# A change to a kernel

A Trainium2 kernel in raw Bass. Each change is traced through the code before it is run; then its result is given, and at the end why.

## The inputs

The reference program's inputs, by name, type and shape:

~~~text
L0_attn_x: float32 [4, 512, 128]
L0_attn_Wq: float32 [128, 128]
L0_attn_Wk: float32 [128, 128]
L0_attn_Wv: float32 [128, 128]
L0_attn_Wo: float32 [128, 128]
L0_ffn_router_w: float32 [128, 8]
L0_ffn_w1: float32 [8, 128, 128]
L0_ffn_w2: float32 [8, 128, 128]
L0_ffn_shared_gate_up: float32 [128, 256]
L0_ffn_shared_down: float32 [128, 128]
L0_ffn_shared_gate_w: float32 [128, 1]
~~~

## The kernel

This version passes the check below. Parts that the changes do not touch are left out, as marked.

~~~python
import concourse.bass as bass
from concourse import mybir
from contextlib import ExitStack
def macaron_block(nc: bass.Bass, x, w1, w2, gate_up, down, router, wq, wk, wv, wo,
                  q_const, k_const, least, causal, ident, ident_b, out):
    f32, f32r, bf16 = mybir.dt.float32, mybir.dt.float32r, mybir.dt.bfloat16
    i32 = mybir.dt.int32
    ALU, ACT, AX = mybir.AluOpType, mybir.ActivationFunctionType, mybir.AxisListType
    P = 128
    B, S, D = x.shape
    E, _, F = w1.shape
    NT = S // P
    H, HD = 16, D // 16
    NP = H // 2
    GH = 4
    NG = H // GH
    C = E + 1
    PARTS = 3
    PROD = 6 * HD
    ROWS_S, ROWS_T = PROD + 6, PROD + 9
    VW = 32
    RW = 10
    EPS = 1e-5
    SPAN = P * (NT * (NT + 1) // 2)
    WID = [S - P * kt for kt in range(NT)]
    ctx = ExitStack()
    with ctx:
        def sb(name, shape, dt=f32):
            return ctx.enter_context(nc.sbuf_tensor(name, shape, dt))
        def sem(name):
            return ctx.enter_context(nc.semaphore(name))
        NW = E * F + 2 * F + 3 * D
# ... lines 33 to 35 left out
        w2_sb = sb("w2_sb", [P, C, D])
        wo_sb = sb("wo_sb", [P, D])
        id_f, id_b = sb("id_f", [P, P]), sb("id_b", [P, P], bf16)
        least_lead = sb("least_lead", [P, E, E])
        causal_sb, masked_s = sb("causal_sb", [P, S]), sb("masked_s", [P, 4, S])
        X = sb("X", [P, B * NT, D])
        stats, mv, rstd = sb("stats", [P, NT, 6]), sb("mv", [P, NT, 2]), sb("rstd", [P, NT])
        vhalf, inverse_root = sb("vhalf", [P, NT]), sb("inverse_root", [P, NT])
        XN = sb("XN", [P, 2, NT, D])
        XH, XL = sb("XH", [P, 3, S], f32r), sb("XL", [P, 3, S], f32r)
# ... lines 46 to 57 left out
        QA = [sb(f"QA{i}", [P, NP, S], bf16) for i in range(2)]
        KA = [sb(f"KA{i}", [P, NP, S], bf16) for i in range(2)]
        VA = [sb(f"VA{i}", [P, NT, H, VW]) for i in range(2)]
        smax = sb("smax", [P, 2, GH, NT])
        smax_rest = sb("smax_rest", [P, GH, NT])
        smax3 = sb("smax3", [P, NT, GH, PARTS], bf16)
        smaxT = sb("smaxT", [GH * PARTS, 2, S], bf16)
        probs = [sb(f"probs{i}", [P, GH, SPAN]) for i in range(2)]
        OT = sb("OT", [P, S])
        rden = sb("rden", [P, NT, GH])
        AO = sb("AO", [P, NT, D])
        AT = sb("AT", [P, S])
        scratch = nc.dram_tensor("qk_scratch", [2, B, P, 6, S], bf16, kind="Internal").ap()
        banks = [ctx.enter_context(nc.psum_tensor(f"bank{i}", [P, S], f32)) for i in range(8)]
        Y_BANK, M0, M1 = banks[3:6], banks[6], banks[7]
        T_BANK, O_BANK, MISC = [banks[3], banks[4], banks[1]], banks[5], banks[6]
        ld_x = [sem(f"ld_x{b}") for b in range(B)]
        ld_w = [sem(f"ld_weights{k}") for k in range(5)]
        ld_mask, ld_c, ld_cf, ld_w2, ld_ac = sem("ld_mask"), sem("ld_c"), sem("ld_cf"), sem("ld_w2"), sem("ld_ac")
        w_high, w_split = sem("w_high"), sem("w_split")
        va_set = sem("va_set")
        mv_ready, root_ready = sem("mv_ready"), sem("root_ready")
        xn_ready, xt_ready, xh_ready, xl_ready = sem("xn_ready"), sem("xt_ready"), sem("xh_ready"), sem("xl_ready")
        lg_ready, shift_ready, ex_ready = sem("lg_ready"), sem("shift_ready"), sem("ex_ready")
        sm_ready, lead_ready, above_ready = sem("sm_ready"), sem("lead_ready"), sem("above_ready")
        coef_ready = sem("coef_ready")
        h_ready, act_ready, up_used = sem("h_ready"), sem("act_ready"), sem("up_used")
        y_ready, y_used = sem("y_ready"), sem("y_used")
        side_scaled, side_added, x_ffn3 = sem("side_scaled"), sem("side_added"), sem("x_ffn3")
        qk_ready, qk_high, qk_sub = sem("qk_ready"), sem("qk_high"), sem("qk_sub")
        mid_qk, parts_ready = sem("mid_qk"), sem("parts_ready")
        v_ready, v_sb = sem("v_ready"), sem("v_sb")
        scr_q, scr_k = sem("scr_q"), sem("scr_k")
        rows_ready = [[sem(f"rows_ready{i}_{g}") for g in range(NG)] for i in range(2)]
        aot_ready, at_sb, wo_ready, x_att = sem("aot_ready"), sem("at_sb"), sem("wo_ready"), sem("x_att")
        s_ready, s_used = sem("s_ready"), sem("s_used")
        nm3_ready, nmt_ready, nmt_sb = sem("nm3_ready"), sem("nmt_ready"), sem("nmt_sb")
        nm_rows = [sem("nm_rows0"), sem("nm_rows1")]
        t_ready, exp_done, masked = sem("t_ready"), sem("exp_done"), sem("masked")
        pv_ready, ot_sb, ott_ready, ott_used = sem("pv_ready"), sem("ot_sb"), sem("ott_ready"), sem("ott_used")
        stored = sem("stored")
        dve_chain, pool_chain = sem("dve_chain"), sem("pool_chain")
        block = ctx.enter_context(nc.Block())
        HID = E + 2
        LATER = (((0, 2), None), ((1, 0), (0, 3)), (None, (1, 1)), (None, (1, 2))), \
                (((2, 2), None), ((2, 3), None), (None, None), (None, None))
        XN_STEP = {2: 1}
        CUTS = ((0, 2 * F), (2 * F, 6 * F), (6 * F, (E + 2) * F), ((E + 2) * F, NW))
        NU = 10
        ORDER = ((0, 0), (0, 1), (0, 2), (1, 0), (0, 3), (1, 1), (1, 2), (1, 3), (2, 0), (2, 1), (2, 2), (2, 3))
        def ln_index(kind, b):
            return ORDER.index((kind, b))
        EARLY = 2 * NU
        EARLY_STEPS = {(2, 7): 1, (2, 8): 2, (3, 0): 2, (3, 1): 2, (3, 2): 1, (3, 3): 2, (3, 4): 2, (3, 5): 2,
                       (3, 6): 2, (3, 7): 2, (3, 8): 2}
        SIDE = tuple(C * (B - 1) + n for n in (1, 3, 5, 7))
        def y_count(i):
            return i - sum(s < i for s in SIDE)
        def score_bank(u):
            return banks[(2, 7)[u % 2]] if u < EARLY else banks[(2, 7, 0)[(u - EARLY) % 3]]
        def early_scores(j, n):
            first = sum(EARLY_STEPS[k] for k in EARLY_STEPS if k < (j, n))
            return [divmod(u, NU) for u in range(first, first + EARLY_STEPS.get((j, n), 0))]
        def h_slot(i):
            return i % (2 if B - 2 <= i // HID < B else 3)
        def h_previous(i):
            return max((k for k in range(max(0, i - 4), i) if h_slot(k) == h_slot(i)), default=None)
        def score_units(g):
            heads = [GH * g + k for k in (1, 0, 3, 2)]
            return ([[(0, h, 3)] for h in heads] + [[(3 * P, h, 0), (0, h, 2)] for h in heads]
                    + [[(0, h, 1), (2 * P, h + 2, 1)] for h in heads[:2]])
        def prob_units(g):
            heads = range(GH * g, GH * g + GH)
            return ([[(0, h, 0)] for h in heads] + [[(0, h, 3), (P, h, 1)] for h in heads]
                    + [[(0, h, 2), (2 * P, h + 2, 2)] for h in heads[:2]])
        POS = {0: 0, 3: 512, 1: 640, 2: 1024}
        NGT = B * NG
        STEPS = range(0, NGT + 1)
        QK_SCALE = (float(HD) ** -0.5, 1.0)
        XT_AT, VALUES_AT = {0: 2, 5: 3}, {4: 2, 8: 3}
        def projected_at(n, phase):
            return XT_AT.get(n + 1 - phase)
        OUT_SLOT = 7
        VALUE_SLOTS = ((0, 2), (1, 9))
        LAST_LN = 3
        XT_TAIL = ((NGT - 2, 4), (NGT - 1, 3))
        def batch_done(n):
            b, rest = divmod(n - 5, NG)
            return b if rest == 0 and 0 <= b < B else None
        @block.sync
        def _(sp):
            for t in (0, 1):
                sp.dma_start(X[:, t, :], x[0, t * P:(t + 1) * P, :]).then_inc(ld_x[0], 16)
            sp.dma_start(w_raw[:, 0:2 * F].rearrange("p (e f) -> p e f", f=F),
                         w1[0:2].rearrange("e d f -> d e f")).then_inc(ld_w[1], 16)
            sp.dma_start(w_raw[:, 2 * F:6 * F].rearrange("p (e f) -> p e f", f=F),
                         w1[2:6].rearrange("e d f -> d e f")).then_inc(ld_w[2], 16)
            sp.dma_start(w2_sb[:, 0:E, :], w2.rearrange("e f d -> f e d")).then_inc(ld_w2, 16)
            sp.dma_start(w_raw[:, 6 * F:E * F].rearrange("p (e f) -> p e f", f=F),
                         w1[6:E].rearrange("e d f -> d e f")).then_inc(ld_w[3], 16)
            sp.dma_start(w_raw[:, E * F:(E + 2) * F], gate_up).then_inc(ld_w[3], 16)
            sp.dma_start(w2_sb[:, E, :], down).then_inc(ld_w2, 16)
            for b in range(1, B):
                sp.dma_start(X[:, b * NT:(b + 1) * NT, :], x[b].rearrange("(t p) d -> p t d", p=P)).then_inc(ld_x[b], 16)
            for i, w in enumerate((wq, wk, wv)):
                sp.dma_start(w_raw[:, (E + 2) * F + i * D:(E + 2) * F + (i + 1) * D], w).then_inc(ld_w[4], 16)
            sp.dma_start(id_b[:, :], ident_b).then_inc(ld_ac, 16)
            sp.dma_start(wo_sb[:, :], wo).then_inc(ld_ac, 16)
            sp.dma_start(causal_sb[:, :], causal).then_inc(ld_mask, 16)
            for i in range(2):
                for par in range(2):
                    sp.dma_start(QA[i][64 * par + PROD:64 * par + PROD + 6, :, :], q_const[par]).then_inc(ld_ac, 16)
                    sp.dma_start(KA[i][64 * par + PROD:64 * par + PROD + 9, :, :], k_const[par]).then_inc(ld_ac, 16)
            def write_parts(b, i):
                sp.wait_ge(parts_ready, 2 * b + i + 1)
                part, dst = qk_parts[:, b % 2, i], scratch[i, b]
                if i == 0:
                    sp.dma_start(dst[:, 0:3, :], part[:, 0, :].unsqueeze(1).broadcast_to([P, 3, S])).then_inc(scr_q, 16)
                    sp.dma_start(dst[:, 3:5, :], part[:, 1, :].unsqueeze(1).broadcast_to([P, 2, S])).then_inc(scr_q, 16)
                    sp.dma_start(dst[:, 5, :], part[:, 2, :]).then_inc(scr_q, 16)
                else:
                    sp.dma_start(dst[:, 0:3, :], part[:, 0:3, :]).then_inc(scr_k, 16)
                    sp.dma_start(dst[:, 3:5, :], part[:, 0:2, :]).then_inc(scr_k, 16)
                    sp.dma_start(dst[:, 5, :], part[:, 0, :]).then_inc(scr_k, 16)
            def read_rows(G):
                b, g = divmod(G, NG)
                if b >= 2:
                    sp.wait_ge(t_ready, NU * (G - 2 * NG + 1))
                pairs = slice(GH // 2 * g, GH // 2 * (g + 1))
                for i, (scr, to) in enumerate(((scr_q, QA), (scr_k, KA))):
                    sp.wait_ge(scr, 48 * (b + 1))
                    rows = scratch[i, b].rearrange("(pair par d) s n -> par d s pair n", par=2, d=HD)
                    for par in range(2):
                        sp.dma_start(to[b % 2][64 * par:64 * par + PROD, pairs, :],
                                     rows[par][:, :, pairs, :].rearrange("d s pair n -> (d s) pair n")).then_inc(rows_ready[b % 2][g], 16)
            def maximum_rows(G):
                b, g = divmod(G, NG)
                sp.wait_ge(nmt_sb, G + 1)
                for hh in range(GH):
                    h = GH * g + hh
                    sp.dma_start(QA[b % 2][64 * (h % 2) + ROWS_S:64 * (h % 2) + ROWS_T, h // 2, :],
                                 smaxT[PARTS * hh:PARTS * (hh + 1), G % 2, :]).then_inc(nm_rows[G % 2], 16)
            write_parts(0, 0)
            write_parts(0, 1)
            for G in range(NG):
                read_rows(G)
            write_parts(1, 0)
            maximum_rows(0)
            write_parts(1, 1)
            for n in STEPS:
                if 0 <= n + 1 < NGT:
                    maximum_rows(n + 1)
                if n + NG < NGT:
                    read_rows(n + NG)
                if (b := projected_at(n, 2)) is not None:
                    write_parts(b, 0)
                if (b := projected_at(n, 3)) is not None:
                    write_parts(b, 1)
            for b in range(B):
                sp.wait_ge(y_used, y_count(C * (B + b + 1)))
                sp.dma_start(out[b].rearrange("(t p) d -> p t d", p=P), X[:, b * NT:(b + 1) * NT, :]).then_inc(stored, 16)
            sp.wait_ge(stored, 16 * B)
        @block.gpsimd
        def _(pool):
            count = [0]
            def link(ins):
                count[0] += 1
                ins.then_inc(pool_chain, 1)
                pool.wait_ge(pool_chain, count[0])
            def inverse_deviation():
                link(nc.gpsimd.tensor_scalar(vhalf[:, :], mv[:, :, 1], EPS, None, ALU.add))
                return nc.gpsimd.tensor_tensor(rstd[:, :], vhalf[:, :], inverse_root[:, :], ALU.pow)
            def layer_norm(n, b):
                pool.wait_ge(mv_ready, n + 1)
                link(inverse_deviation())
                if n >= 2:
                    pool.wait_ge(xt_ready, n - 1)
                link(nc.gpsimd.tensor_tensor(XN[:, n % 2], X[:, b * NT:(b + 1) * NT, :],
                                             mv[:, :, 0:1].broadcast_to([P, NT, D]), ALU.subtract))
                nc.gpsimd.tensor_tensor(XN[:, n % 2], XN[:, n % 2], rstd[:, :].unsqueeze(2).broadcast_to([P, NT, D]),
                                        ALU.mult).then_inc(xn_ready, 1)
            def route(j):
                pool.wait_ge(sm_ready, j + 1)
                other = ex[:, :, :].unsqueeze(2).broadcast_to([P, NT, E, E])
                own = ex[:, :, :].unsqueeze(3).broadcast_to([P, NT, E, E])
                nc.gpsimd.tensor_tensor(lead[:, :, :, :], other, own, ALU.subtract).then_inc(lead_ready, 1)
                pool.wait_ge(above_ready, j)
                half = E // 2
# ... lines 246 to 251 left out
                if j >= 2:
                    pool.wait_ge(y_used, y_count(C * (j - 1)))
                if j - 2 == B - 1:
                    pool.wait_ge(side_scaled, len(SIDE))
# ... lines 256 to 258 left out
            def add_side(k):
                pool.wait_ge(side_scaled, k + 1)
                if k >= 2:
                    pool.wait_ge(side_added, k - 1)
                nc.gpsimd.tensor_tensor(side[:, 0], side[:, 0], side[:, 1 + (k - 1) % 2], ALU.add).then_inc(side_added, 1)
            def finish_ffn3():
                pool.wait_ge(side_added, len(SIDE) - 1)
                pool.wait_ge(y_used, y_count(C * B))
                xt = X[:, (B - 1) * NT:B * NT, :]
                nc.gpsimd.tensor_tensor(xt, xt, side[:, 0], ALU.add).then_inc(x_ffn3, 1)
            def ffn(kind):
                for b in range(B):
                    before, after = LATER[kind][b]
                    if kind == 0 and b == 2:
                        low_qk(0, 0)
                        low_qk(0, 1)
                    if before:
                        layer_norm(ln_index(*before), before[1])
                    if kind == 0 and b == B - 1:
                        split_smax(0)
                        low_qk(1, 0)
                        add_side(1)
                        low_qk(1, 1)
                        add_side(2)
                    if b + 1 < B:
                        route(B * kind + b + 1)
                    if after:
                        layer_norm(ln_index(*after), after[1])
                    if kind == 0 and b == B - 1:
                        add_side(3)
                        split_smax(1)
                        finish_ffn3()
# ... lines 291 to 298 left out
            def low_qk(b, i):
                pool.wait_ge(mid_qk, 2 * b + i + 1)
                nc.gpsimd.tensor_tensor(qk_parts[:, b % 2, i, 2, :], qk_rest[:, i, :], qk_parts[:, b % 2, i, 1, :],
                                        ALU.subtract).then_inc(parts_ready, 1)
            def split_smax(G):
                pool.wait_ge(s_used, NU * (G + 1))
                if G >= 1:
                    pool.wait_ge(nmt_ready, G)
                m = smax[:, G % 2].rearrange("p h t -> p t h")
                r = smax_rest[:, :, :].rearrange("p h t -> p t h")
                link(nc.gpsimd.tensor_copy(smax3[:, :, :, 0], m))
                link(nc.gpsimd.tensor_tensor(r, m, smax3[:, :, :, 0], ALU.subtract))
                link(nc.gpsimd.tensor_copy(smax3[:, :, :, 1], r))
                nc.gpsimd.tensor_tensor(smax3[:, :, :, 2], r, smax3[:, :, :, 1], ALU.subtract).then_inc(nm3_ready, 1)
            def mask(G, tiles):
                for kt, need in tiles:
                    pool.wait_ge(exp_done, NU * G + need)
                    blk = probs[G % 2][:, :, POS[kt]:POS[kt] + P]
                    nc.gpsimd.affine_select(out=blk, in_=blk, compare_op=ALU.is_ge, fill=0.0, base=0,
                                            pattern=[[0, GH], [1, P]], channel_multiplier=-1).then_inc(masked, 1)
            ffn(0)
            for n in STEPS:
                if 0 <= n < NGT:
                    mask(n, ((0, 4), (3, 8), (1, 8)))
                for k in range(2):
                    if (b := projected_at(n, 2 + k)) is not None:
                        low_qk(b, k)
                if 0 <= n + 2 < NGT:
                    split_smax(n + 2)
                if 0 <= n < NGT:
                    mask(n, ((2, 10),))
                if n == LAST_LN:
                    layer_norm(ln_index(1, B - 1), B - 1)
                if n == NGT - 6:
                    layer_norm(ln_index(2, 0), 0)
                if n == NGT - 4:
                    layer_norm(ln_index(2, 1), 1)
            route(B)
            ffn(1)
        @block.scalar
        def _(ac):
            for t in (2, 3):
                ac.dma_start(X[:, t, :], x[0, t * P:(t + 1) * P, :]).then_inc(ld_x[0], 16)
            ac.dma_start(id_f[:, :], ident).then_inc(ld_c, 16)
            ac.dma_start(rt_raw[:, :], router).then_inc(ld_w[0], 16)
            ac.dma_start(least_lead[:, :, :], least.partition_broadcast(P)).then_inc(ld_cf, 16)
            def high_weights(k):
                ac.wait_ge(ld_w[k], 16 * (1, 1, 1, 2, 3)[k])
                if k == 0:
                    nc.scalar.activation(rt_parts[:, 0:RW], rt_raw[:, :], ACT.Copy).then_inc(w_high, 1)
                else:
                    c = slice(*CUTS[k - 1])
                    nc.scalar.activation(w_hi[:, c], w_raw[:, c], ACT.Copy).then_inc(w_high, 1)
            def split_xt(n):
                ac.wait_ge(xt_ready, n + 1)
                nc.scalar.activation(XH[:, n % 3, :], M0[:, :], ACT.Copy).then_inc(xh_ready, 1)
            def silu(i):
                j, n = divmod(i, C)
                ac.wait_ge(h_ready, HID * j + n + 1)
                if i >= 3:
                    ac.wait_ge(y_ready, i - 2)
                nc.scalar.activation(act[:, i % 3, :], banks[h_slot(HID * j + n)][:, :], ACT.Silu).then_inc(act_ready, 1)
            def router_silu(j):
                ac.wait_ge(shift_ready, j + 1)
                if j >= 1:
                    ac.wait_ge(coef_ready, j)
                nc.scalar.activation(th[:, :], lg[:, :, E],
                                     ACT.Tanh, scale=0.5).then_inc(ex_ready, 1)
                nc.scalar.activation(sl[:, :, :], shifted[:, :, :], ACT.Silu).then_inc(ex_ready, 1)
            def ffn(kind):
                for b in range(B):
                    j = B * kind + b
                    for n in range(C):
                        if j != B or n > 1:
                            silu(C * j + n)
                        if C * j + n - 1 in SIDE:
                            scale_side(SIDE.index(C * j + n - 1))
                        if b + 1 < B:
                            if n == XN_STEP.get(j, 0) + 1 and j != B:
                                split_xt(ln_index(2 * kind, b + 1))
                            if n == XN_STEP.get(j, 0) + 4:
                                router_silu(j + 1)
                        if j == B - 3 and n == 3:
                            high_weights(4)
                        if (j, n) in PROJECT_ACT:
                            part, *of = PROJECT_ACT[j, n]
                            part(*of)
                        if n == 3 and j == B:
                            copy_at(B - 1)
            def scale_side(k):
                i = SIDE[k]
                j, n = divmod(i, C)
                ac.wait_ge(y_ready, i + 1)
                if k == 0:
                    ac.wait_ge(coef_ready, j + 1)
                if k >= 3:
                    ac.wait_ge(side_added, k - 2)
                dst = side[:, 0 if k == 0 else 1 + (k - 1) % 2]
                for t in range(NT):
# ... lines 398 to 400 left out
            def high_qk(b, i):
                ac.wait_ge(qk_ready, 2 * b + i + 1)
                if b >= 2:
                    ac.wait_ge((scr_q, scr_k)[i], 48 * (b - 1))
                nc.scalar.activation(qk_parts[:, b % 2, i, 0, :], MISC[:, :], ACT.Copy, scale=QK_SCALE[i]).then_inc(qk_high, 1)
            def middle_qk(b, i):
                ac.wait_ge(qk_sub, 2 * b + i + 1)
                nc.scalar.activation(qk_parts[:, b % 2, i, 1, :], qk_rest[:, i, :], ACT.Copy).then_inc(mid_qk, 1)
            def values(b):
                ac.wait_ge(v_ready, b + 1)
                ac.wait_ge(va_set, 2)
                if b >= 2:
                    ac.wait_ge(pv_ready, NG * (b - 1))
                nc.scalar.activation(VA[b % 2][:, :, :, 0:HD],
                                     M0[:, :].rearrange("p (t h d) -> p t h d", t=NT, d=HD), ACT.Copy).then_inc(v_sb, 1)
            def exps(G, i):
                u = NU * G + i
                ac.wait_ge(t_ready, u + 1)
                if i == 0 and G >= 2:
                    ac.wait_ge(pv_ready, G - 1)
                a = prob_units(G % NG)[i]
                head = a[0][1] - GH * (G % NG)
# ... lines 423 to 430 left out
            def copy_smax(G):
                ac.wait_ge(nmt_ready, G + 1)
                if G >= 2:
                    ac.wait_ge(nm_rows[G % 2], 64 * (G // 2))
                nc.scalar.activation(smaxT[:, G % 2, :], MISC[0:GH * PARTS, 0:S // 2].bitcast(bf16), ACT.Copy).then_inc(nmt_sb, 1)
            def copy_out(G):
                ac.wait_ge(pv_ready, G + 1)
                if G >= 1:
                    ac.wait_ge(ott_ready, G)
                nc.scalar.activation(OT[:, :], O_BANK[:, :], ACT.Copy).then_inc(ot_sb, 1)
            def copy_at(b):
                ac.wait_ge(aot_ready, b + 1)
                if b >= 1:
                    ac.wait_ge(wo_ready, b)
                nc.scalar.activation(AT[:, :], M0[:, :], ACT.Copy).then_inc(at_sb, 1)
            PROJECT_ACT = {(1, 5): (split_xt, ln_index(1, 0)), (1, 7): (high_qk, 0, 0), (1, 8): (middle_qk, 0, 0),
                           (2, 0): (high_qk, 0, 1), (2, 1): (middle_qk, 0, 1),
                           (3, 3): (split_xt, ln_index(1, 1)), (3, 4): (high_qk, 1, 0), (3, 5): (middle_qk, 1, 0),
                           (3, 6): (copy_smax, 0), (3, 7): (high_qk, 1, 1), (3, 8): (middle_qk, 1, 1)}
            def load_table(k, function):
                nc.scalar.activation(table[:, k:k + 1], rt_raw[:, 0:1], function)
            ac.wait_ge(ld_w[0], 16)
            load_table(0, ACT.Silu)
            for k in range(2):
                high_weights(k)
            split_xt(0)
            for k in range(2, 4):
                high_weights(k)
            router_silu(0)
            ffn(0)
            load_table(1, ACT.Exp)
            for n in STEPS:
                for i in range(NU):
                    if 0 <= n < NGT:
                        exps(n, i)
                    if (n, i) in VALUE_SLOTS:
                        values(VALUE_SLOTS.index((n, i)))
                    if i == 3 and 0 <= n + 1 < NGT:
                        copy_smax(n + 1)
                    if (b := projected_at(n, 1)) is not None:
                        if i == 9:
                            split_xt(ln_index(1, b))
                    for k in range(2):
                        if (b := projected_at(n, 2 + k)) is not None:
# ... lines 475 to 492 left out
        def _(v):
            count = [0]
            def link(ins):
                count[0] += 1
                ins.then_inc(dve_chain, 1)
                v.wait_ge(dve_chain, count[0])
            def moments(kind, b):
                n = ln_index(kind, b)
                if n >= 1:
                    v.wait_ge(xn_ready, n)
                if kind == 0:
                    v.wait_ge(ld_x[b], 64 if b == 0 else 16)
                elif kind == 1:
                    v.wait_ge(y_used, y_count(C * (b + 1)))
                    if b == B - 1:
                        v.wait_ge(x_ffn3, 1)
                else:
                    v.wait_ge(x_att, b + 1)
                for t in range(NT):
                    i = nc.vector.bn_stats(stats[:, t, :], X[:, b * NT + t, :])
                link(i)
                for t in range(NT):
                    i = nc.vector.bn_aggr(mv[:, t, :], stats[:, t, :])
                i.then_inc(mv_ready, 1)
            def split_xt(n):
                v.wait_ge(xh_ready, n + 1)
                nc.vector.tensor_tensor(XL[:, n % 3, :], M0[:, :], XH[:, n % 3, :], ALU.subtract).then_inc(xl_ready, 1)
            halves = M1[:, 0:2 * RW * NT].rearrange("p (t a e) -> p t a e", a=2, e=RW)
            def router_shift(j):
                v.wait_ge(lg_ready, j + 1)
                if j >= 1:
                    v.wait_ge(ex_ready, 2 * j)
                link(nc.vector.tensor_copy(low[:, :, :], halves[:, :, 1, 0:C]))
                link(nc.vector.tensor_tensor(lg[:, :, :], halves[:, :, 0, 0:C], low[:, :, :], ALU.add))
                link(nc.vector.tensor_reduce(nmx[:, :], lg[:, :, 0:E], AX.X, ALU.max, negate=True))
                nc.vector.scalar_tensor_tensor(shifted[:, :, :], lg[:, :, 0:E], -1.0,
                                        nmx[:, :].unsqueeze(2).broadcast_to([P, NT, E]), ALU.add, ALU.add).then_inc(shift_ready, 1)
            def route_exp(j):
                v.wait_ge(ex_ready, 2 * (j + 1))
                if j >= 1:
                    v.wait_ge(coef_ready, j)
                link(nc.vector.tensor_tensor(rest[:, :, :], shifted[:, :, :], sl[:, :, :], ALU.subtract))
                link(nc.vector.reciprocal(rest[:, :, :], rest[:, :, :]))
                link(nc.vector.tensor_tensor(ex[:, :, :], sl[:, :, :], rest[:, :, :], ALU.mult))
                link(nc.vector.tensor_reduce(ssum[:, :], ex[:, :, :], AX.X, ALU.add))
                nc.vector.reciprocal(rsum[:, :], ssum[:, :]).then_inc(sm_ready, 1)
            def route_above(j):
                v.wait_ge(lead_ready, j)
                nc.vector.tensor_tensor(above[:, :, :, :], lead[:, :, :, :],
                                        least_lead[:, :, :].unsqueeze(1).broadcast_to([P, NT, E, E]),
                                        ALU.is_gt).then_inc(above_ready, 1)
            def first_route():
                other = ex[:, :, :].unsqueeze(2).broadcast_to([P, NT, E, E])
                own = ex[:, :, :].unsqueeze(3).broadcast_to([P, NT, E, E])
                link(nc.vector.tensor_tensor(lead[:, :, :, :], other, own, ALU.subtract))
                v.wait_ge(ld_cf, 16)
                link(nc.vector.tensor_tensor(above[:, :, :, :], lead[:, :, :, :],
# ... lines 550 to 553 left out
                nc.vector.tensor_scalar(coef[:, 0, :, E], th[:, :], 1.0, 0.25, ALU.add, ALU.mult)
                v.wait_ge(sm_ready, 1)
                nc.vector.tensor_tensor(coef[:, 0, :, 0:E], kept[:, :, :],
                                        rsum[:, :].unsqueeze(2).broadcast_to([P, NT, E]), ALU.mult).then_inc(coef_ready, 1)
            def gate_up(j):
                i = C * j + E
                v.wait_ge(act_ready, i + 1)
                v.wait_ge(h_ready, HID * (j + 1))
                if j >= 1:
                    v.wait_ge(y_ready, C * j)
                nc.vector.tensor_tensor(gated[:, :], act[:, i % 3, :], banks[h_slot(HID * j + E + 1)][:, :],
                                        ALU.mult).then_inc(up_used, 1)
            def accumulate(i):
                j, n = divmod(i, C)
                b = j % B
                v.wait_ge(y_ready, i + 1)
                if n == 0:
                    v.wait_ge(coef_ready, j + 1)
                    if j >= B:
                        v.wait_ge(x_att, b + 1)
                if i >= 1:
                    v.wait_ge(y_used, y_count(i))
                for t in range(NT):
                    m = nc.vector.scalar_tensor_tensor(X[:, b * NT + t, :], Y_BANK[i % 3][:, t * P:(t + 1) * P],
                                                       coef[:, j % 2, t, n:n + 1], X[:, b * NT + t, :], ALU.mult, ALU.add)
                m.then_inc(y_used, 1)
            def ffn(kind):
                for b in range(B):
                    j = B * kind + b
                    for n in range(C):
                        if n == C - 2:
                            gate_up(j)
                        if C * j + n not in SIDE:
                            accumulate(C * j + n)
                        if b + 1 < B:
                            late = XN_STEP.get(j, 0)
                            if n == late and j != B:
                                split_xt(ln_index(2 * kind, b + 1))
                            if n == late + 2:
                                router_shift(j + 1)
                            if n == late + 3:
                                route_exp(j + 1)
                            if n == min(late + 6, C - 1):
                                route_above(j + 1)
                        if n == 4 and j == B - 3:
                            low_weights(4)
                        if j == B and n == 0:
                            normalise(NGT - 1)
                        if j == B and n == 5:
                            add_attention(B - 1)
                        if (j, n) in PROJECT_DVE:
                            part, *of = PROJECT_DVE[j, n]
                            part(*of)
                        before, after = LATER[kind][b]
                        if before and n == 1:
                            moments(*before)
                        if after and n == 6:
                            moments(*after)
                        for G, i in early_scores(j, n):
                            maxima(G, i)
            def rest_qk(b, i):
                v.wait_ge(qk_high, 2 * b + i + 1)
                if b >= 1:
                    v.wait_ge(parts_ready, 2 * (b - 1) + i + 1)
                nc.vector.scalar_tensor_tensor(qk_rest[:, i, :], MISC[:, :], QK_SCALE[i], qk_parts[:, b % 2, i, 0, :],
                                               ALU.mult, ALU.subtract).then_inc(qk_sub, 1)
            def low_weights(k):
                v.wait_ge(w_high, k + 1)
                if k == 0:
                    nc.vector.tensor_tensor(rt_parts[:, RW:2 * RW], rt_raw[:, :], rt_parts[:, 0:RW], ALU.subtract).then_inc(w_split, 1)
                else:
                    c = slice(*CUTS[k - 1])
                    nc.vector.tensor_tensor(w_lo[:, c], w_raw[:, c], w_hi[:, c], ALU.subtract).then_inc(w_split, 1)
            def maxima(G, i):
                u = NU * G + i
# ... lines 629 to 642 left out
            def normalise(G):
                g = G % NG
                v.wait_ge(ott_ready, G + 1)
                o = MISC[:, :].rearrange("p (t h c) -> p t h c", t=NT, h=GH)
                link(nc.vector.reciprocal(rden[:, :, :], o[:, :, :, HD]))
                if g == 0 and G >= NG:
                    v.wait_ge(aot_ready, G // NG)
                dst = AO[:, :, GH * HD * g:GH * HD * (g + 1)].rearrange("p t (h d) -> p t h d", d=HD)
                i = nc.vector.tensor_tensor(dst, o[:, :, :, 0:HD], rden[:, :, :].unsqueeze(3).broadcast_to([P, NT, GH, HD]),
                                            ALU.mult)
                i.then_inc(ott_used, 1)
            def add_attention(b):
                v.wait_ge(wo_ready, b + 1)
                xt = X[:, b * NT:(b + 1) * NT, :]
                nc.vector.tensor_tensor(xt, xt, M0[:, :].rearrange("p (t d) -> p t d", t=NT), ALU.add).then_inc(x_att, 1)
            PROJECT_DVE = {(1, 4): (split_xt, ln_index(1, 0)), (1, 6): (rest_qk, 0, 0), (1, 8): (rest_qk, 0, 1),
                           (3, 2): (split_xt, ln_index(1, 1)), (3, 3): (rest_qk, 1, 0), (3, 7): (rest_qk, 1, 1)}
            moments(0, 0)
            v.wait_ge(root_ready, 1)
            for t in range(NT):
                i = nc.vector.tensor_scalar(XN[:, 0, t, :], X[:, t, :], mv[:, t, 0:1], rstd[:, t:t + 1],
                                            ALU.subtract, ALU.mult)
            i.then_inc(xn_ready, 1)
            low_weights(0)
            low_weights(1)
            split_xt(0)
            low_weights(2)
            moments(0, 1)
            router_shift(0)
            low_weights(3)
            route_exp(0)
            first_route()
            ffn(0)
            for n in STEPS:
                for i in range(NU):
                    if 0 <= n + 2 < NGT:
                        maxima(n + 2, i)
                    if i == OUT_SLOT and 0 <= n - 2 < NGT:
                        normalise(n - 2)
                    if n == LAST_LN and i == 6:
                        moments(1, B - 1)
                    if (b := projected_at(n, 1)) is not None:
                        if i == 9:
                            split_xt(ln_index(1, b))
                    for k in range(2):
                        if (b := projected_at(n, 2 + k)) is not None and i == 5:
# ... lines 689 to 701 left out
            ffn(1)
        @block.tensor
        def _(pe):
            def three_pass(dst, w_h, w_l, m_h, m_l):
                nc.tensor.matmul(dst, w_h, m_h, start=True, stop=False)
                nc.tensor.matmul(dst, w_h, m_l, start=False, stop=False)
                return nc.tensor.matmul(dst, w_l, m_h, start=False, stop=True)
            last_use = [None]
            def take_misc(used, value):
                if last_use[0]:
                    pe.wait_ge(*last_use[0])
                last_use[0] = (used, value)
            def transpose_xn(n, used, value):
                pe.wait_ge(xn_ready, n + 1)
                take_misc(used, value)
                for t in range(NT):
                    i = nc.tensor.transpose(M0[:, t * P:(t + 1) * P], XN[:, n % 2, t, :], id_f[:, :])
                i.then_inc(xt_ready, 1)
            def logits(j, n):
                pe.wait_ge(xl_ready, n + 1)
                if j >= 1:
                    pe.wait_ge(shift_ready, j)
                for t in range(NT):
                    c = slice(t * P, (t + 1) * P)
                    dst = M1[:, 2 * RW * t:2 * RW * (t + 1)]
                    nc.tensor.matmul(dst, XH[:, n % 3, c], rt_parts[:, :], start=True, stop=False)
                    i = nc.tensor.matmul(dst, XL[:, n % 3, c], rt_parts[:, :], start=False, stop=True)
                i.then_inc(lg_ready, 1)
            def hidden(j, n):
                i = HID * j + n
                ln = ln_index(2 * (j // B), j % B)
                if n == 0:
                    pe.wait_ge(xl_ready, ln + 1)
                if j == 0 and n in (0, 2, 6):
                    pe.wait_ge(w_split, {0: 2, 2: 3, 6: 4}[n])
                if (previous := h_previous(i)) is not None:
                    jj, nn = divmod(previous, HID)
                    if nn == E + 1:
                        pe.wait_ge(up_used, jj + 1)
                    else:
                        pe.wait_ge(act_ready, C * jj + nn + 1)
                c = slice(n * F, (n + 1) * F)
                three_pass(banks[h_slot(i)][:, :], w_hi[:, c], w_lo[:, c], XH[:, ln % 3, :], XL[:, ln % 3, :]).then_inc(h_ready, 1)
            def combine(j, n):
                i = C * j + n
                if n == E:
                    pe.wait_ge(up_used, j + 1)
                else:
                    pe.wait_ge(act_ready, i + 1)
                if i >= 3:
                    if i - 3 in SIDE:
                        pe.wait_ge(side_scaled, SIDE.index(i - 3) + 1)
                    else:
                        pe.wait_ge(y_used, y_count(i - 2))
                if j == 0 and n == 0:
                    pe.wait_ge(ld_w2, 32)
                if j == B and n == 2:
                    pe.wait_ge(ot_sb, NGT)
                for t in range(NT):
                    r = slice(t * P, (t + 1) * P)
                    a = gated[:, r] if n == E else act[:, i % 3, r]
                    m = nc.tensor.matmul(Y_BANK[i % 3][:, r], a, w2_sb[:, n, :], start=True, stop=True)
                m.then_inc(y_ready, 1)
            def ffn(kind):
                for b in range(B):
                    j, ln = B * kind + b, ln_index(2 * kind, b)
                    if j == 0:
                        hidden(j, 0)
                        hidden(j, 1)
                    for n in range(C):
                        if n + 2 < HID:
                            hidden(j, n + 2)
                        elif b + 1 < B:
                            hidden(j + 1, 0)
                            hidden(j + 1, 1)
                        combine(j, n)
                        if b + 1 < B:
                            nxt, late = ln_index(2 * kind, b + 1), XN_STEP.get(j, 0)
                            if n == late and j != B:
                                transpose_xn(nxt, xl_ready, nxt + 1)
                            if n == late + 2:
                                logits(j + 1, nxt)
                        if (j, n) in PROJECT_PE:
                            if (j, n) == (1, 6):
                                pe.wait_ge(w_split, 5)
                            part, *of = PROJECT_PE[j, n]
                            part(*of)
                        for G, k in early_scores(j, n):
                            score_pair(G - 2, k)
                        if j == B:
                            if n == 0:
                                transpose_out(NGT - 1)
                            if n == 2:
                                transpose_ao(B - 1)
                            if n == 4:
                                output(B - 1)
            def project(b, i):
                ln = ln_index(1, b)
                pe.wait_ge(xl_ready, ln + 1)
                take_misc(qk_sub, 2 * b + i + 1)
                c = slice((E + 2) * F + i * D, (E + 2) * F + (i + 1) * D)
                three_pass(MISC[:, :], w_hi[:, c], w_lo[:, c], XH[:, ln % 3, :], XL[:, ln % 3, :]).then_inc(qk_ready, 1)
            def values(b):
                ln = ln_index(1, b)
                c = slice((E + 2) * F + 2 * D, (E + 2) * F + 3 * D)
                take_misc(v_sb, b + 1)
                for t in range(NT):
                    r = slice(t * P, (t + 1) * P)
                    m = three_pass(MISC[:, r], XH[:, ln % 3, r], XL[:, ln % 3, r], w_hi[:, c], w_lo[:, c])
                m.then_inc(v_ready, 1)
# ... lines 812 to 835 left out
            def transpose_smax(G):
                pe.wait_ge(nm3_ready, G + 1)
                take_misc(nmt_sb, G + 1)
                dst = MISC[0:GH * PARTS, 0:S // 2].bitcast(bf16)
                for t in range(NT):
                    i = nc.tensor.transpose(dst[:, t * P:(t + 1) * P], smax3[:, t, :, :].rearrange("p h a -> p (h a)"), id_b[:, :])
                i.then_inc(nmt_ready, 1)
# ... lines 843 to 860 left out
            def score_pair(n, i):
                t = scores_t_steps(n, i) if 0 <= n < NGT else iter((0, 0))
                s = score_steps(n + 2, i) if 0 <= n + 2 < NGT else iter((0, 0))
                for _ in range(2):
                    next(t)
                    next(s)
            PIECES = ((0, 0, 256), (0, 256, 512), (3, 384, 512), (1, 128, 512), (2, 256, 512))
            PIECE_SLOTS = (2, 3, 5, 6, 8)
# ... lines 869 to 884 left out
            def transpose_out(G):
                pe.wait_ge(ot_sb, G + 1)
                take_misc(ott_used, G + 1)
                for t in range(NT):
                    i = nc.tensor.transpose(MISC[:, t * P:(t + 1) * P], OT[:, t * P:(t + 1) * P], id_f[:, :])
                i.then_inc(ott_ready, 1)
            def transpose_ao(b):
                pe.wait_ge(ott_used, NG * (b + 1))
                take_misc(at_sb, b + 1)
                for t in range(NT):
                    i = nc.tensor.transpose(MISC[:, t * P:(t + 1) * P], AO[:, t, :], id_f[:, :])
                i.then_inc(aot_ready, 1)
            def output(b):
                take_misc(x_att, b + 1)
                for t in range(NT):
                    m = nc.tensor.matmul(MISC[:, t * P:(t + 1) * P], AT[:, t * P:(t + 1) * P], wo_sb[:, :], start=True, stop=True)
                m.then_inc(wo_ready, 1)
            ln0, ln1 = ln_index(1, 0), ln_index(1, 1)
            PROJECT_PE = {(1, 4): (transpose_xn, ln0, xl_ready, ln0 + 1), (1, 6): (project, 0, 0), (1, 8): (project, 0, 1),
                          (3, 2): (transpose_xn, ln1, xl_ready, ln1 + 1), (3, 3): (project, 1, 0), (3, 5): (transpose_smax, 0),
                          (3, 6): (project, 1, 1)}
            pe.wait_ge(ld_c, 16)
            transpose_xn(0, xl_ready, 1)
            pe.wait_ge(w_split, 1)
            logits(0, 0)
            ffn(0)
            pe.wait_ge(up_used, B)
            for n in STEPS:
                for i in range(NU):
                    if n == 0 and i == 0:
                        pe.wait_ge(y_used, y_count(C * B))
                        pe.wait_ge(side_scaled, len(SIDE))
                    score_pair(n, i)
                    if (n, i) in VALUE_SLOTS:
                        values(VALUE_SLOTS.index((n, i)))
                    if i == 3 and 0 <= n + 1 < NGT:
                        transpose_smax(n + 1)
                    if i == OUT_SLOT and 0 <= n - 2 < NGT:
# ... lines 923 to 925 left out
                    if (b := projected_at(n, 1)) is not None:
                        if i == 9:
                            transpose_xn(ln_index(1, b), xl_ready, ln_index(1, b) + 1)
                    if (b := projected_at(n, 2)) is not None and i == 4:
                        project(b, 0)
# ... lines 931 to 948 left out
def kernel(**inputs):
# ... lines 950 to 955 left out
    H, S, E, P = 16, 512, 8, 128
    slopes = np.array([1.0 / ((2.0 ** 8) ** (1.0 / H)) ** (i + 1) for i in range(H)], np.float32)
    def parts(a):
        out, rest = [], np.asarray(a, np.float64)
        for _ in range(3):
            out.append(rest.astype(np.float32).astype(bf))
            rest = rest - out[-1].astype(np.float64)
        return out
# ... lines 964 to 984 left out
    for name, v in arrays.items():
        v = np.ascontiguousarray(v)
        data["in_" + name] = v
        args.append(nc.dram_tensor("in_" + name, v.shape, mybir.dt.from_np(v.dtype), kind="ExternalInput").ap())
    args.append(nc.dram_tensor("out_x", a["L0_attn_x"].shape, mybir.dt.float32, kind="ExternalOutput").ap())
# ... lines 990 to 993 left out
~~~

## The check

Each version is built for the chip and then run in the instruction-level simulator with its race detector on. The run must end, and the outputs must be finite and agree with the reference within bounds. A version can fail by a data race, a semaphore race, a deadlock, NaN or inf, wrong values, a read of memory that it has not written, or a refusal by the build. The simulator fills memory that was never written with NaN and refuses most reads of bytes that still belong to an earlier tile.

## Change 1, to the kernel above

~~~diff
--- before.py
+++ after.py
@@ -78,6 +78,8 @@
         va_set = sem("va_set")
         mv_ready, root_ready = sem("mv_ready"), sem("root_ready")
         xn_ready, xt_ready, xh_ready, xl_ready = sem("xn_ready"), sem("xt_ready"), sem("xh_ready"), sem("xl_ready")
+        xn_half, xt_half, xh_half, xl_half = sem("xn_half"), sem("xt_half"), sem("xh_half"), sem("xl_half")
+        y_half, x_half = sem("y_half"), sem("x_half")
         lg_ready, shift_ready, ex_ready = sem("lg_ready"), sem("shift_ready"), sem("ex_ready")
         sm_ready, lead_ready, above_ready = sem("sm_ready"), sem("lead_ready"), sem("above_ready")
         coef_ready = sem("coef_ready")
@@ -99,6 +101,7 @@
         dve_chain, pool_chain = sem("dve_chain"), sem("pool_chain")
         block = ctx.enter_context(nc.Block())
         HID = E + 2
+        FIRST, SECOND = slice(0, S // 2), slice(S // 2, S)
         LATER = (((0, 2), None), ((1, 0), (0, 3)), (None, (1, 1)), (None, (1, 2))), \
                 (((2, 2), None), ((2, 3), None), (None, None), (None, None))
         XN_STEP = {2: 1}
@@ -213,10 +216,16 @@
                     write_parts(b, 0)
                 if (b := projected_at(n, 3)) is not None:
                     write_parts(b, 1)
-            for b in range(B):
+            for b in range(B - 1):
                 sp.wait_ge(y_used, y_count(C * (B + b + 1)))
                 sp.dma_start(out[b].rearrange("(t p) d -> p t d", p=P), X[:, b * NT:(b + 1) * NT, :]).then_inc(stored, 16)
-            sp.wait_ge(stored, 16 * B)
+            last = out[B - 1].rearrange("(t p) d -> p t d", p=P)
+            t0, th_, t1 = (B - 1) * NT, (B - 1) * NT + NT // 2, B * NT
+            sp.wait_ge(x_half, 1)
+            sp.dma_start(last[:, 0:NT // 2, :], X[:, t0:th_, :]).then_inc(stored, 16)
+            sp.wait_ge(y_used, y_count(2 * B * C))
+            sp.dma_start(last[:, NT // 2:NT, :], X[:, th_:t1, :]).then_inc(stored, 16)
+            sp.wait_ge(stored, 16 * (B + 1))
         @block.gpsimd
         def _(pool):
             count = [0]
@@ -323,10 +332,10 @@
                 for k in range(2):
                     if (b := projected_at(n, 2 + k)) is not None:
                         low_qk(b, k)
+                if 0 <= n < NGT:
+                    mask(n, ((2, 10),))
                 if 0 <= n + 2 < NGT:
                     split_smax(n + 2)
-                if 0 <= n < NGT:
-                    mask(n, ((2, 10),))
                 if n == LAST_LN:
                     layer_norm(ln_index(1, B - 1), B - 1)
                 if n == NGT - 6:
@@ -453,7 +462,10 @@
             load_table(0, ACT.Silu)
             for k in range(2):
                 high_weights(k)
-            split_xt(0)
+            ac.wait_ge(xt_half, 1)
+            nc.scalar.activation(XH[:, 0, FIRST], M0[:, FIRST], ACT.Copy).then_inc(xh_half, 1)
+            ac.wait_ge(xt_ready, 1)
+            nc.scalar.activation(XH[:, 0, SECOND], M0[:, SECOND], ACT.Copy).then_inc(xh_ready, 1)
             for k in range(2, 4):
                 high_weights(k)
             router_silu(0)
@@ -566,7 +578,10 @@
             def accumulate(i):
                 j, n = divmod(i, C)
                 b = j % B
-                v.wait_ge(y_ready, i + 1)
+                if i == 2 * B * C - 1:
+                    v.wait_ge(y_half, 1)
+                else:
+                    v.wait_ge(y_ready, i + 1)
                 if n == 0:
                     v.wait_ge(coef_ready, j + 1)
                     if j >= B:
@@ -574,8 +589,12 @@
                 if i >= 1:
                     v.wait_ge(y_used, y_count(i))
                 for t in range(NT):
+                    if i == 2 * B * C - 1 and t == NT // 2:
+                        v.wait_ge(y_ready, i + 1)
                     m = nc.vector.scalar_tensor_tensor(X[:, b * NT + t, :], Y_BANK[i % 3][:, t * P:(t + 1) * P],
                                                        coef[:, j % 2, t, n:n + 1], X[:, b * NT + t, :], ALU.mult, ALU.add)
+                    if i == 2 * B * C - 1 and t == NT // 2 - 1:
+                        m.then_inc(x_half, 1)
                 m.then_inc(y_used, 1)
             def ffn(kind):
                 for b in range(B):
@@ -662,10 +681,15 @@
             for t in range(NT):
                 i = nc.vector.tensor_scalar(XN[:, 0, t, :], X[:, t, :], mv[:, t, 0:1], rstd[:, t:t + 1],
                                             ALU.subtract, ALU.mult)
+                if t == NT // 2 - 1:
+                    i.then_inc(xn_half, 1)
             i.then_inc(xn_ready, 1)
             low_weights(0)
             low_weights(1)
-            split_xt(0)
+            v.wait_ge(xh_half, 1)
+            nc.vector.tensor_tensor(XL[:, 0, FIRST], M0[:, FIRST], XH[:, 0, FIRST], ALU.subtract).then_inc(xl_half, 1)
+            v.wait_ge(xh_ready, 1)
+            nc.vector.tensor_tensor(XL[:, 0, SECOND], M0[:, SECOND], XH[:, 0, SECOND], ALU.subtract).then_inc(xl_ready, 1)
             low_weights(2)
             moments(0, 1)
             router_shift(0)
@@ -718,10 +742,14 @@
                     i = nc.tensor.transpose(M0[:, t * P:(t + 1) * P], XN[:, n % 2, t, :], id_f[:, :])
                 i.then_inc(xt_ready, 1)
             def logits(j, n):
-                pe.wait_ge(xl_ready, n + 1)
-                if j >= 1:
+                if j == 0:
+                    pe.wait_ge(xl_half, 1)
+                else:
+                    pe.wait_ge(xl_ready, n + 1)
                     pe.wait_ge(shift_ready, j)
                 for t in range(NT):
+                    if j == 0 and t == NT // 2:
+                        pe.wait_ge(xl_ready, 1)
                     c = slice(t * P, (t + 1) * P)
                     dst = M1[:, 2 * RW * t:2 * RW * (t + 1)]
                     nc.tensor.matmul(dst, XH[:, n % 3, c], rt_parts[:, :], start=True, stop=False)
@@ -761,6 +789,8 @@
                     r = slice(t * P, (t + 1) * P)
                     a = gated[:, r] if n == E else act[:, i % 3, r]
                     m = nc.tensor.matmul(Y_BANK[i % 3][:, r], a, w2_sb[:, n, :], start=True, stop=True)
+                    if i == 2 * B * C - 1 and t == NT // 2 - 1:
+                        m.then_inc(y_half, 1)
                 m.then_inc(y_ready, 1)
             def ffn(kind):
                 for b in range(B):
@@ -904,7 +934,15 @@
                           (3, 2): (transpose_xn, ln1, xl_ready, ln1 + 1), (3, 3): (project, 1, 0), (3, 5): (transpose_smax, 0),
                           (3, 6): (project, 1, 1)}
             pe.wait_ge(ld_c, 16)
-            transpose_xn(0, xl_ready, 1)
+            pe.wait_ge(xn_half, 1)
+            take_misc(xl_ready, 1)
+            for t in range(NT):
+                if t == NT // 2:
+                    pe.wait_ge(xn_ready, 1)
+                i = nc.tensor.transpose(M0[:, t * P:(t + 1) * P], XN[:, 0, t, :], id_f[:, :])
+                if t == NT // 2 - 1:
+                    i.then_inc(xt_half, 1)
+            i.then_inc(xt_ready, 1)
             pe.wait_ge(w_split, 1)
             logits(0, 0)
             ffn(0)
~~~

### Trace

1. The diff, hunk by hunk.
- Hunk 1: new semaphores `xn_half`, `xt_half`, `xh_half`, `xl_half`, `y_half`, `x_half`.
- Hunk 2: `FIRST, SECOND` = columns 0:256 and 256:512 (S = 512, NT = 4).
- Hunk 3 (sync): the last batch's store becomes two DMAs, gated by `x_half` and `y_used`; `stored` target becomes `16 * (B + 1)`.
- Hunk 4 (pool): `mask(n, ((2, 10),))` moves ahead of `split_smax(n + 2)`; touches `probs`, `exp_done`, `masked`, `s_used`, `nmt_ready`, `smax3`.
- Hunk 5 (scalar): `split_xt(0)` becomes two copies from `M0` (bank 6) into `XH[:, 0]`.
- Hunks 6, 7 (vector `accumulate`): for i = 2BC − 1, waits `y_half`, then `y_ready` at t = 2; increments `x_half` at t = 1.
- Hunk 8 (vector): `xn_half` at t = 1; `split_xt(0)` becomes two subtractions from `M0` into `XL[:, 0]`.
- Hunk 9 (tensor `logits`): j = 0 waits `xl_half`, then `xl_ready` at t = 2; writes `M1` (bank 7).
- Hunk 10 (tensor `combine`): `y_half` at t = 1 for the last i.
- Hunk 11 (tensor): the first `transpose_xn` is unrolled with `xn_half`, `xn_ready`, `xt_half`, `xt_ready`.

2. Constants. E = 8, C = 9, B = 4 (`LATER` has four entries a kind), NGT = 16. The last i is 71, j = 7, n = 8, and `Y_BANK[71 % 3]` = `banks[5]`. `M0` = `banks[6]`, [128, 512] fp32: 2 KiB a partition, exactly one bank, so `FIRST` and `SECOND` share one bank on all four quadrants. The Trainium skill, PSUM — Partial Sum Buffer, states that any two different engines on one bank × quadrant at the same time collide, even at disjoint columns and even read against read, and that the guard has to go by bank rather than by address.

3. Bank 6, tensor against scalar. Tensor loop by hand:
- `pe.wait_ge(xn_half, 1)`; `take_misc(xl_ready, 1)` waits on nothing, since `last_use[0]` is None.
- t = 0 writes `M0[:, 0:128]`; t = 1 writes `M0[:, 128:256]` and increments `xt_half` to 1.
- t = 2: `pe.wait_ge(xn_ready, 1)`, writes `M0[:, 256:384]`; t = 3 writes `M0[:, 384:512]`, `xt_ready` = 1.

Scalar: `ac.wait_ge(xt_half, 1)`, then the Copy reading `M0[:, FIRST]`. Is this read kept apart from transposes t = 2 and t = 3? The scalar instructions before it wait on `ld_w[0]` and `ld_w[1]` (`high_weights(0)`, `high_weights(1)`), which are DMA semaphores with no tie to the tensor engine. The tensor engine's waits before t = 2 are `ld_c`, `xn_half` and `xn_ready`; none names `xh_half`. `xn_ready` comes from the vector `tensor_scalar` at t = 3, which precedes every vector wait on the scalar engine. The old `ac.wait_ge(xt_ready, n + 1)` covered all four transposes; the new first read has lost that. The bytes read are written and complete, but the read of bank 6 is unordered against two tensor writes to bank 6 on all 128 partitions.

4. Bank 6, vector against the others. `v.wait_ge(xh_half, 1)` precedes the subtraction reading `M0[:, FIRST]`. Ahead of it, `low_weights(1)` waits `w_high` ≥ 2, which the scalar engine gives before its first half copy. Does any line order it after the scalar read of `M0[:, SECOND]`? That read increments `xh_ready`, and `v.wait_ge(xh_ready, 1)` stands only after the first subtraction. So a vector read and a scalar read of bank 6 are free to overlap, and the vector read is also unordered with transposes t = 2, 3, since `xh_half` implies only `xt_half`. This is a second unguarded pair in the same bank. The second subtraction is sound: `xh_ready` implies `xt_ready` and the end of the second scalar read.

5. Operands and first reads in `logits(0, 0)`. t = 0, 1 read `XH[:, 0, 0:256]` and `XL[:, 0, 0:256]` behind `xl_half`, which follows `xh_half`. t = 2, 3 read columns 256:512 behind `pe.wait_ge(xl_ready, 1)`. Each vector subtraction has one PSUM input and one SBUF input, a legal form; the slices are fp32-aligned. The output is bank 7, first read by `router_shift(0)` behind `lg_ready`. `hidden(0, 0)` keeps `pe.wait_ge(xl_ready, ln + 1)` and reads all 512 columns; the first half of `XL` is covered by the earlier `xl_half` wait. The next writer of `M0` waits `xl_ready` ≥ 1 through `take_misc`. `xh_ready`, `xl_ready`, `xt_ready` and `xn_ready` each still get one increment for n = 0, so later counts stand.

6. Bank 5 at the end. `combine(7, 8)`: t = 0, 1 write `banks[5][:, 0:256]`, `y_half` = 1 at t = 1; t = 2, 3 write columns 256:512 with no wait between; `y_ready` = 72 at t = 3. `accumulate(71)` waits `y_half` ≥ 1 and `y_used` ≥ `y_count(71)` = 71 − 4 = 67, then reads columns 0:128 and 128:256. Does `y_used` ≥ 67 order these reads after matmuls t = 2, 3? It marks the end of `accumulate(70)`, which waited only `y_ready` ≥ 71, the end of `combine(7, 7)`. `v.wait_ge(y_ready, i + 1)` arrives only at t = 2. The same bank conflict recurs here, tensor write against vector read.

7. Stores. b = 0, 1, 2 keep their waits, 41, 50, 59. The last batch is X tiles 12 to 15. The first DMA reads tiles 12, 13 behind `x_half`, raised by the t = 1 instruction of `accumulate(71)`; tile 12 is written by the t = 0 instruction directly before it, the same last-instruction signalling that `y_used` carries. The later vector writes go to tiles 14, 15, disjoint SBUF bytes. The second DMA waits `y_count(72)` = 68, the final value: 72 accumulations less the 4 in `SIDE`. Five DMAs give 80 = 16 × 5, and only the full total is awaited.

8. Pool reorder. Can `mask(n, ((2, 10),))`, needing `exp_done` ≥ 10n + 10, block something that the exps need? For n = 0 it precedes `split_smax(2)`, whose `nm3_ready` ≥ 3 is awaited by `transpose_smax(2)` at tensor step 1, i = 3. The exps of group n follow `t_ready` from `score_pair(n, i)` at step n, whose maximum rows come from `split_smax(n)`, issued at pool step n − 2. At n = 13, `split_smax(15)` feeds tensor step 14; at n = 14, 15 no split remains. The two calls touch `probs` and `smax3` separately, and `masked` increments keep their order. The inner waits of `score_steps`, `scores_t_steps` and `weigh_values` are left out, so this covers the printed lines only; those show no cycle.

9. Weighing. The counts balance, every new read finds written bytes, and the new operands are legal. The bank conflicts rest on waits missing from fully printed code. First met is step 3: the scalar read of `M0[:, FIRST]` behind `xt_half` alone, against transposes into `M0[:, 256:512]`; step 4 follows at once and step 6 comes at the end of the run. The remaining doubt is whether the detector tracks PSUM by bank or by byte; the check's failure list names a PSUM bank conflict. The forecast is a data race on bank 6.

Verdict before the run: it fails with a data race (chance of passing: 7 in 100).

### Result

The version failed with a data race.

~~~text
PsumBankConflict: PSUM bank conflict (core 0): Activation READ(bank6) and the earlier PE WRITE(bank6) both use PSUM bank 6, partitions 0-31, and nothing orders them: the earlier instruction is PE instruction #4 and engine Activation is only synchronized with PE instructions through #2.
Prior Instruction I-3130 :  PE Matmult out=[dt.float32@bank6_set+384:[[512, 128], [1, 128]]] in=[dt.float32@id_f_set:[[128, 128], [1, 128]], dt.float32@XN_set+384:[[1024, 128], [1, 128]]] start_tensor_calc=True stop_tensor_calc=True is_transpose=True tile_size=(128, 128) tile_position=(0, 0)  update:S[xt_ready]++1
Current Instruction I-840 : ACT Activation wait:S[xt_half]>=1 out=[dt.float32r@XH_set:[[1536, 128], [1, 256]]] in=[dt.float32@bank6_set:[[512, 128], [1, 256]], 0, 1, 0] func=ActivationFunctionType.Copy  update:S[xh_half]++1
~~~

## Trying a fix

Step 3 found this fault: `I-840` is the Copy of `M0[:, FIRST]` behind `xt_half`, and `I-3130`, at +384 with `xt_ready`, is transpose t = 3 into the same bank. Steps 4 and 6 name the sibling conflicts. Each half needs its own bank, at both ends.

~~~diff
--- before.py
+++ after.py
@@ -103,4 +103,6 @@
         HID = E + 2
         FIRST, SECOND = slice(0, S // 2), slice(S // 2, S)
+        def y_bank(i, t):
+            return M0 if i == 2 * B * C - 1 and t >= NT // 2 else Y_BANK[i % 3]
         LATER = (((0, 2), None), ((1, 0), (0, 3)), (None, (1, 1)), (None, (1, 2))), \
                 (((2, 2), None), ((2, 3), None), (None, None), (None, None))
@@ -466,5 +468,5 @@
             nc.scalar.activation(XH[:, 0, FIRST], M0[:, FIRST], ACT.Copy).then_inc(xh_half, 1)
             ac.wait_ge(xt_ready, 1)
-            nc.scalar.activation(XH[:, 0, SECOND], M0[:, SECOND], ACT.Copy).then_inc(xh_ready, 1)
+            nc.scalar.activation(XH[:, 0, SECOND], Y_BANK[2][:, SECOND], ACT.Copy).then_inc(xh_ready, 1)
             for k in range(2, 4):
                 high_weights(k)
@@ -592,5 +594,5 @@
                     if i == 2 * B * C - 1 and t == NT // 2:
                         v.wait_ge(y_ready, i + 1)
-                    m = nc.vector.scalar_tensor_tensor(X[:, b * NT + t, :], Y_BANK[i % 3][:, t * P:(t + 1) * P],
+                    m = nc.vector.scalar_tensor_tensor(X[:, b * NT + t, :], y_bank(i, t)[:, t * P:(t + 1) * P],
                                                        coef[:, j % 2, t, n:n + 1], X[:, b * NT + t, :], ALU.mult, ALU.add)
                     if i == 2 * B * C - 1 and t == NT // 2 - 1:
@@ -690,5 +692,5 @@
             nc.vector.tensor_tensor(XL[:, 0, FIRST], M0[:, FIRST], XH[:, 0, FIRST], ALU.subtract).then_inc(xl_half, 1)
             v.wait_ge(xh_ready, 1)
-            nc.vector.tensor_tensor(XL[:, 0, SECOND], M0[:, SECOND], XH[:, 0, SECOND], ALU.subtract).then_inc(xl_ready, 1)
+            nc.vector.tensor_tensor(XL[:, 0, SECOND], Y_BANK[2][:, SECOND], XH[:, 0, SECOND], ALU.subtract).then_inc(xl_ready, 1)
             low_weights(2)
             moments(0, 1)
@@ -789,5 +791,5 @@
                     r = slice(t * P, (t + 1) * P)
                     a = gated[:, r] if n == E else act[:, i % 3, r]
-                    m = nc.tensor.matmul(Y_BANK[i % 3][:, r], a, w2_sb[:, n, :], start=True, stop=True)
+                    m = nc.tensor.matmul(y_bank(i, t)[:, r], a, w2_sb[:, n, :], start=True, stop=True)
                     if i == 2 * B * C - 1 and t == NT // 2 - 1:
                         m.then_inc(y_half, 1)
@@ -940,5 +942,6 @@
                 if t == NT // 2:
                     pe.wait_ge(xn_ready, 1)
-                i = nc.tensor.transpose(M0[:, t * P:(t + 1) * P], XN[:, 0, t, :], id_f[:, :])
+                dst = M0 if t < NT // 2 else Y_BANK[2]
+                i = nc.tensor.transpose(dst[:, t * P:(t + 1) * P], XN[:, 0, t, :], id_f[:, :])
                 if t == NT // 2 - 1:
                     i.then_inc(xt_half, 1)
~~~

The second half starts in `banks[5]`, whose next writer `combine(0, 2)` follows the `xl_ready` wait of `hidden(0, 0)`. The last half goes to `M0`, whose last readers are covered by `xl_ready` ≥ 12 in `hidden(7, 0)`. Each half is read only behind its own semaphore, and no count changes. The remaining risk is the pool reorder, which the first fault may have hidden and whose partner waits are partly left out. Chance of passing: 86 in 100.

The patched version passed the check.

The run confirms that separate banks close the conflict at the start, and it finds none at the end; the patched version was not run on a chip. The patch cures the fault: no wait is added, both half-way reads and the split store stay, and nothing of the change is given up. The pool reorder passes in this version, but no run tested it or the bank change at i = 71 alone. The printed lines show no further place to mend.

## Why change 1 failed

The deciding rule comes from the Trainium skill, PSUM — Partial Sum Buffer: two engines may not use one bank × quadrant at once, even at disjoint columns. That page gives status 1004 and mostly wrong reads, so a run on a chip goes wrong when the accesses overlap in time. Before the change, `ac.wait_ge(xt_ready, n + 1)` covered all four transposes, the vector read followed the whole scalar read through `xh_ready`, and `v.wait_ge(y_ready, i + 1)` covered all four matmuls.

The trace in hindsight. Step 3 decided it, on the bank rule of step 2. One clause there needs a check, and it holds: `xn_ready`'s producer "precedes every vector wait on the scalar engine". It follows `v.wait_ge(root_ready, 1)`, whose increment is left out, but none of the scalar lines ahead of `ac.wait_ge(xt_half, 1)`, all printed, raises `root_ready`, and no printed wait before it names `xh_half`, so the finding stands. The counts 67, 68, 41, 50, 59 and 80 recount correctly. The message settles step 9's doubt: the detector tracks by bank. One clause of step 9 is false: the check's failure list names a data race, not a PSUM bank conflict. The conflicts of steps 4 and 6 were not run separately; the patched version puts the second half in another bank at both places. Step 8 rested partly on left-out lines; the patched version keeps that reorder and passed. Its clause that `split_smax(n)` is "issued at pool step n − 2" holds only from group 2 on: `ffn(0)` issues `split_smax(0)` and `split_smax(1)` before the loop over `STEPS`. The finding does not change, since both still come before the first moved mask.

To carry over. When a producer and consumer pair on a PSUM tile is split into column halves with a half-way semaphore, check whether both halves lie in one 2 KiB bank on the same quadrants. If they do, the half-way semaphore alone does not order the early reader against another engine's later writes to that bank or other engines' reads of it. Either another wait must order them, or each half needs its own bank.
